# A change to a kernel

A Trainium2 kernel in Tile for eight cores. Each change is traced through the code before it is run; then its result is given, and at the end why.

## The inputs

From the reference program:

~~~python
kernel_name = 'mk_prb_d1_jaxref_r8_42e1d9'
~~~

The reference program's inputs, by name, type and shape, before any split over the cores:

~~~text
L0_attn_hidden_states: bfloat16 [1, 1024, 512]
L0_attn_in_proj_w: bfloat16 [18560, 512]
L0_attn_conv_w: bfloat16 [10240, 1, 4]
L0_attn_conv_b: bfloat16 [10240]
L0_attn_dt_bias: bfloat16 [128]
L0_attn_A_log: bfloat16 [128]
L0_attn_D: bfloat16 [128]
L0_attn_norm_w: bfloat16 [8192]
L0_attn_out_proj_w: bfloat16 [512, 8192]
L0_ffn_weight: bfloat16 [512, 512]
L0_ffn_bias: bfloat16 [512]
L0_ffn_weight_scale: bfloat16 [512, 16, 1]
L0_ffn_weight_zp: bfloat16 [512, 16, 1]
~~~

## The kernel

This version passes the check below.

~~~python
from contextlib import ExitStack
import numpy as np
import ml_dtypes
import concourse.bass as bass
import concourse.tile as tile
from concourse import mybir
F32 = mybir.dt.float32
BF = mybir.dt.bfloat16
ALU = mybir.AluOpType
ACT = mybir.ActivationFunctionType
S, HID, NH, HD, CH = 1024, 512, 16, 64, 1024
NC = 8
PRE = "L0_attn_"
GROUPS = [list(range(8))]
C8 = ("core_a", "core_b", "hbm")
MAGIC = 12582912.0
def input_shard_spec():
    return {
        "L0_attn_dt_bias": (C8,),
        "L0_attn_A_log": (C8,),
        "L0_attn_D": (C8,),
        "L0_attn_norm_w": (C8,),
        "L0_attn_out_proj_w": (None, C8),
        "L0_ffn_weight": (None, C8),
        "L0_ffn_weight_scale": (None, C8, None),
        "L0_ffn_weight_zp": (None, C8, None),
    }
def _tables():
    p = np.arange(128)
    q = p % 32
    s, hp = q // 4, q % 4
    i = np.arange(128)
    f = np.zeros((128, 12 + 128 * 3 + 64), np.float32)
    for k in range(4):
        step = (hp == k) * 1.0 - (hp == k - 1) * 1.0
        f[:, 4 + k] = step * (s < 3)
        f[:, 8 + k] = step * ((s >= 3) & (s < 6))
    f[:, 12:140] = p[:, None] == i
    f[:, 140:268] = p[:, None] <= i
    f[:, 268:396] = p[:, None] > i
    f[:, 396:460] = (p % 64)[:, None] == np.arange(64)
    return f
def kernel(tc, ins, outs):
    nc = tc.nc
    out = outs[0]
    x_d = ins[PRE + "hidden_states"][0]
    w_d = ins[PRE + "in_proj_w"]
    cw_d = ins[PRE + "conv_w"]
    cb_d = ins[PRE + "conv_b"]
    dtb_d = ins[PRE + "dt_bias"]
    al_d = ins[PRE + "A_log"]
    D_d = ins[PRE + "D"]
    nw_d = ins[PRE + "norm_w"]
    wo_d = ins[PRE + "out_proj_w"]
    fw_d = ins["L0_ffn_weight"]
    fb_d = ins["L0_ffn_bias"]
    fs_d = ins["L0_ffn_weight_scale"]
    fz_d = ins["L0_ffn_weight_zp"]
    pid = nc.partition_id()
    v, g, sc, te, sy = nc.vector, nc.gpsimd, nc.scalar, nc.tensor, nc.sync
    ET = mybir.EngineType
    ALL = {ET.PE, ET.Activation, ET.DVE, ET.Pool, ET.SP}
    tab_d = nc.inline_tensor(_tables(), "tab")
    eye_d = nc.inline_tensor(np.eye(128).astype(ml_dtypes.bfloat16), "eye")
    ea_d = nc.dram_tensor("ea_scratch", [NC, NH, 128], BF)
    with ExitStack() as es:
        es.enter_context(tc.manual_schedule(engines=ALL))
        cp = es.enter_context(tc.sbuf_pool(name="const", bufs=1))
        pp = es.enter_context(tc.psum_pool(name="ps", bufs=4))
        ps1 = ExitStack()
        pe_ = ps1.enter_context(tc.psum_pool(name="pse", bufs=1))
        e1 = ExitStack()
        ep = e1.enter_context(tc.sbuf_pool(name="early", bufs=1))
        x_sb = ep.tile([128, NC, HID], BF, name="x_sb")
        WT = cp.tile([128, 4, 2320], BF, name="WT")
        WoT = cp.tile([128, 8, 512], BF, name="WoT")
        tab = ep.tile([128, 460], F32, name="tab_sb")
        dtb = ep.tile([128, 16], BF, name="dtb")
        alog = ep.tile([128, 16], BF, name="alog")
        Dbc = ep.tile([128, 16], BF, name="Dbc")
        cw = ep.tile([128, 10, 4], BF, name="cw")
        cb = ep.tile([128, 2], BF, name="cb")
        nw = ep.tile([128, 8], BF, name="nw")
        cbz = cp.tile([128, 512], BF, name="cbz")
        xr = ep.tile([128, NC, 64], BF, name="xr")
        fw = ep.tile([128, 4, 64], BF, name="fw")
        fs = ep.tile([128, 4, 2], BF, name="fs")
        fz = ep.tile([128, 4, 2], BF, name="fz")
        fb = ep.tile([65, 512], BF, name="fb")
        U = cp.tile([128, 10, S + 4], BF, name="U")
        Rt = ep.tile([128, NC, 128], BF, name="Rt")
        nhalf = cp.tile([128, NC], F32, name="nhalf")
        cwf = cw_d[:, 0, :]
        idb = cp.tile([128, 128], BF, name="idb")
        g.dma_start(out=idb[:], in_=eye_d[:])
        for e, c in ((sy, 0), (sc, 1), (sy, 2), (sc, 3)):
            e.dma_start(out=x_sb[:, c, :], in_=x_d[c * 128 : (c + 1) * 128, :])
        for c in range(4, 8, 2):
            sc.dma_start(out=x_sb[:, c : c + 2, :], in_=x_d[c * 128 : (c + 2) * 128, :].rearrange("(c p) k -> p c k", p=128))
        sc.preload_act_table_set("natural_log_exp_and_others")
        sc.dma_start(out=dtb[:], in_=dtb_d[:].partition_broadcast(128))
        sc.dma_start(out=alog[:], in_=al_d[:].partition_broadcast(128))
        sc.dma_start(out=tab[:], in_=tab_d[:])
        sy.dma_start_transpose(out=WT[:, :, 16:144], in_=w_d[bass.ds(pid * 128 + 16384, 128), :])
        sy.dma_start_transpose(out=WT[:, :, 0:16], in_=w_d[bass.ds(pid * 16 + 18432, 16), :])
        sy.dma_start_transpose(out=WT[:, :, 144:272], in_=w_d[bass.ds(pid * 128 + 17408, 128), :])
        for t in range(2):
            sy.dma_start_transpose(out=WT[:, :, 272 + 512 * t : 784 + 512 * t], in_=w_d[bass.ds(pid * 1024 + 8192 + 512 * t, 512), :])
        sy.dma_start(out=cw[:, 0:8, :], in_=cwf[bass.ds(pid * 1024, 1024), :].rearrange("(t p) k -> p t k", p=128))
        sy.dma_start(out=cw[:, 8, :], in_=cwf[bass.ds(pid * 128 + 8192, 128), :])
        sy.dma_start(out=cw[:, 9, :], in_=cwf[bass.ds(pid * 128 + 9216, 128), :])
        sy.dma_start(out=cb[:, 0:1], in_=cb_d[bass.ds(pid * 128 + 8192, 128)].rearrange("(p o) -> p o", o=1))
        sy.dma_start(out=cb[:, 1:2], in_=cb_d[bass.ds(pid * 128 + 9216, 128)].rearrange("(p o) -> p o", o=1))
        sy.dma_start(out=xr[:], in_=x_d[:, bass.ds(pid * 64, 64)].rearrange("(c p) k -> p c k", p=128))
        sy.dma_start(out=fw[:], in_=fw_d[:, :].rearrange("(t p) k -> p t k", p=128))
        sy.dma_start(out=fs[:], in_=fs_d[:, :, 0].rearrange("(t p) k -> p t k", p=128))
        sy.dma_start(out=fz[:], in_=fz_d[:, :, 0].rearrange("(t p) k -> p t k", p=128))
        sy.dma_start(out=fb[64:65, :], in_=fb_d[:].rearrange("(o n) -> o n", o=1))
        sy.dma_start(out=Dbc[:], in_=D_d[:].partition_broadcast(128))
        sy.dma_start(out=nw[:], in_=nw_d[:].rearrange("(t p) -> p t", p=128))
        g.memset(cbz[:], 0.0)
        g.memset(Rt[:], 0.0)
        g.memset(U[:, :, 0:4], 0.0)
        cbx = cb_d[bass.ds(pid * 1024, 1024)].rearrange("(t r k) -> r t k", r=2, k=64)
        for r in range(2):
            sy.dma_start(out=cbz[64 * r : 64 * r + 1, :].rearrange("p (t k) -> p t k", k=64), in_=cbx[r : r + 1])
        sy.dma_start_transpose(out=WT[:, :, 1296:2320], in_=w_d[bass.ds(pid * 1024, 1024), :])
        sy.dma_start_transpose(out=WoT[:], in_=wo_d[:, :])
        idf, trif, slow, id64 = tab[:, 12:140], tab[:, 140:268], tab[:, 268:396], tab[:, 396:460]
        id64b = ep.tile([128, 64], BF, name="id64b")
        selA = ep.tile([128, 4, 128], BF, name="selA")
        selB = ep.tile([128, 4, 128], BF, name="selB")
        maskneg = ep.tile([128, 128], BF, name="maskneg")
        ones_col = cp.tile([128, 1], BF, name="ones_col")
        ones_blk = cp.tile([128, 128], BF, name="ones_blk")
        onesf = ep.tile([128, 128], F32, name="onesf")
        v.memset(nhalf[:], -0.5)
        v.memset(onesf[:], 1.0)
        v.memset(ones_col[:], 1.0)
        v.memset(ones_blk[:], 1.0)
        xnT = cp.tile([128, 4, S], BF, name="xnT")
        mv = ep.tile([128, NC, 2], F32, name="mv")
        rs = ep.tile([128, NC], F32, name="rs")
        ve = ep.tile([128, NC], F32, name="ve")
        Aneg = ep.tile([128, 16], F32, name="Aneg")
        cols = [272 + 128 * t for t in range(8)] + [16, 144]
        def inproj(half, t, eng):
            pu = pp.tile([128, 512], F32, name="pu", tag="mm")
            for k in range(4):
                te.matmul(pu[:], WT[:, k, cols[t] : cols[t] + 128], xnT[:, k, half * 512 : half * 512 + 512], start=k == 0, stop=k == 3)
            o = U[:, t, 4 + half * 512 : 4 + half * 512 + 512]
            if eng == "a":
                sc.copy(o, pu[:])
            else:
                v.tensor_copy(o, pu[:])
        def stats(c):
            st = ep.tile([128, 6], F32, name="st", bufs=4)
            v.bn_stats(st[:], x_sb[:, c, :])
            v.bn_aggr(mv[:, c, :], st[:])
        def rstds(a, b):
            v.tensor_scalar(ve[:, a:b], mv[:, a:b, 1], 1e-5, None, ALU.add)
            g.tensor_tensor(rs[:, a:b], ve[:, a:b], nhalf[:, a:b], ALU.pow)
        def norm(c):
            xn = ep.tile([128, HID], BF, name="xn", bufs=3)
            v.tensor_scalar(xn[:], x_sb[:, c, :], mv[:, c, 0:1], rs[:, c : c + 1], ALU.subtract, ALU.mult)
            pt = pp.tile([128, 4, 128], BF, name="pt", tag="mm")
            for k in range(4):
                te.transpose(pt[:, k, :], xn[:, k * 128 : (k + 1) * 128], idb[:])
            sc.copy(xnT[:, :, c * 128 : (c + 1) * 128], pt[:])
        wps = pp.tile([128, 128], F32, name="wps", tag="mm")
        for i in range(90):
            te.matmul(wps[:], ones_blk[:], ones_blk[:], start=True, stop=True)
        u = ep.tile([128, NC, 16], F32, name="u")
        dt = ep.tile([128, NC, 16], F32, name="dt")
        lnd = ep.tile([128, NC, 16], F32, name="lnd")
        a = ep.tile([128, NC, 16], F32, name="a")
        b16 = [128, 4, 16]
        R = ep.tile([128, S], BF, name="R")
        V = ep.tile([128, 2, 128], F32, name="V")
        V1 = ep.tile([128, 2, 128], F32, name="V1")
        def dtA(half):
            hc = slice(4 * half, 4 * half + 4)
            pdt = pp.tile([128, 4, 16], F32, name="pdt", tag="mm")
            for q in range(4):
                c = 4 * half + q
                for k in range(4):
                    te.matmul(pdt[:, q, :], xnT[:, k, c * 128 : (c + 1) * 128], WT[:, k, 0:16], start=k == 0 and q == 0, stop=k == 3 and q == 3)
            v.tensor_tensor(u[:, hc], pdt[:], dtb[:].unsqueeze(1).to_broadcast(b16), ALU.add)
            v.scalar_tensor_tensor(dt[:, hc], u[:, hc], -1.0, u[:, hc], ALU.mult, ALU.min)
            sc.activation(dt[:, hc], dt[:, hc], ACT.Exp)
            sc.activation(dt[:, hc], dt[:, hc], ACT.Ln, bias=1.0)
        def dtB(half):
            hc = slice(4 * half, 4 * half + 4)
            v.scalar_tensor_tensor(dt[:, hc], u[:, hc], 0.0, dt[:, hc], ALU.max, ALU.add)
            v.tensor_scalar(lnd[:, hc], dt[:, hc], 1e-19, None, ALU.max)
            v.scalar_tensor_tensor(a[:, hc], dt[:, hc], -1.0, Aneg[:].unsqueeze(1).to_broadcast(b16), ALU.mult, ALU.mult)
            sc.activation(lnd[:, hc], lnd[:, hc], ACT.Ln)
        def split(half):
            hc = slice(4 * half, 4 * half + 4)
            vs = slice(64 * half, 64 * half + 64)
            pa = pp.tile([128, 64], F32, name="pa", tag="mm")
            te.matmul(pa[:], trif, a[:, hc].rearrange("p c h -> p (c h)"), start=True, stop=True)
            Rx = Rt[:, hc].rearrange("p c (r z) -> p (c r) z", r=4)
            Rs = Rx[:, :, 0:24].rearrange("p x (w j q) -> p x w j q", w=2, j=3)
            Vx = V[:, :, vs].rearrange("p w (x q) -> p x w q", q=4)
            Vy = V1[:, :, vs].rearrange("p w (x q) -> p x w q", q=4)
            v.tensor_copy(V[:, 0, vs], pa[:])
            v.tensor_tensor(V[:, 1, vs], lnd[:, hc].rearrange("p c h -> p (c h)"), V[:, 0, vs], ALU.subtract)
            v.tensor_copy(Rs[:, :, :, 0, :], Vx)
            v.tensor_tensor(Vy, Vx, Rs[:, :, :, 0, :], ALU.subtract)
            v.tensor_copy(Rs[:, :, :, 1, :], Vy)
            v.tensor_tensor(Rs[:, :, :, 2, :], Vy, Rs[:, :, :, 1, :], ALU.subtract)
            sc.activation(Rx[:, :, 24:28], V[:, 0, vs].rearrange("p (x q) -> p x q", q=4), ACT.Exp)
        def rows(half):
            pR = pp.tile([128, 4, 128], BF, name="pR", tag="mm")
            for q in range(4):
                te.transpose(pR[:, q, :], Rt[:, 4 * half + q, :], idb[:])
            v.tensor_copy(R[:, half * 512 : half * 512 + 512], pR[:].rearrange("p a b -> p (a b)"))
        stats(0)
        stats(1)
        rstds(0, 2)
        stats(2)
        stats(3)
        rstds(2, 4)
        for c in range(4):
            norm(c)
        sc.activation(Aneg[:], alog[:], ACT.Exp)
        stats(4)
        stats(5)
        rstds(4, 6)
        inproj(0, 8, "a")
        dtA(0)
        stats(6)
        inproj(0, 9, "a")
        dtB(0)
        stats(7)
        rstds(6, 8)
        inproj(0, 0, "a")
        norm(4)
        norm(5)
        norm(6)
        split(0)
        norm(7)
        g.tensor_copy(selA[:], tab[:, 4:8].unsqueeze(2).to_broadcast([128, 4, 128]))
        g.tensor_copy(selB[:], tab[:, 8:12].unsqueeze(2).to_broadcast([128, 4, 128]))
        v.tensor_scalar(maskneg[:], slow, -1e30, None, ALU.mult)
        inproj(0, 1, "a")
        dtA(1)
        inproj(0, 2, "a")
        rows(0)
        dtB(1)
        inproj(0, 3, "a")
        rfs = ep.tile([128, 4, 2], F32, name="rfs")
        v.reciprocal(rfs[:], fs[:])
        E = cp.tile([128, NC, 16, 128], BF, name="E")
        pEs = {}
        def estep(half, hp):
            if hp == 0:
                pEs[half] = pe_.tile([128, 4, 4, 128], F32, name="pE")
                for r in range(4):
                    te.matmul(pEs[half][:, r], idb[:], maskneg[:].unsqueeze(1).to_broadcast([128, 4, 128]), start=True, stop=False)
            pE = pEs[half]
            for r in range(4):
                rr = slice(32 * r, 32 * r + 32)
                te.matmul(pE[:, r].rearrange("p a b -> p (a b)"), selA[rr, hp, :], R[rr, half * 512 : half * 512 + 512], start=False, stop=False, skip_group_check=hp > 0)
            for q in range(4):
                c = half * 4 + q
                for r in range(4):
                    rr = slice(32 * r, 32 * r + 32)
                    te.matmul(pE[:, r, q, :], R[rr, c * 128 : c * 128 + 128], selB[rr, hp, :], start=False, stop=hp == 0 and q == 3, skip_group_check=hp > 0)
            sc.activation(E[:, half * 4 : half * 4 + 4, hp::4, :].rearrange("p q r i -> p r q i"), pE[:], ACT.Exp)
        cbf = cp.tile([128, 2], F32, name="cbf")
        diag = cp.tile([128, 8, 4, 64], BF, name="diag")
        diagB = cp.tile([128, 2, 4, 128], BF, name="diagB")
        DI = cp.tile([128, 16, 128], BF, name="DI")
        d1, d2 = [128, 8, 128], [128, 32, 64]
        q32 = ep.tile([128, 4, 2, 32], F32, name="q32")
        dq = ep.tile([128, 4, 64], BF, name="dq")
        b3 = [128, 8, 32]
        q3 = q32[:].rearrange("p t a b -> p (t a) b")
        fs3 = fs[:].rearrange("p t a -> p (t a)").unsqueeze(2).to_broadcast(b3)
        fz3 = fz[:].rearrange("p t a -> p (t a)").unsqueeze(2).to_broadcast(b3)
        rf3 = rfs[:].rearrange("p t a -> p (t a)").unsqueeze(2).to_broadcast(b3)
        xrT = ep.tile([65, S], BF, name="xrT")
        dqT = ep.tile([65, 512], BF, name="dqT")
        xrn = ep.tile([128, NC, 64], BF, name="xrn")
        b64 = [128, NC, 64]
        g.tensor_tensor(xrn[:], xr[:], mv[:, :, 0:1].to_broadcast(b64), ALU.subtract)
        g.tensor_tensor(xrn[:], xrn[:], rs[:].unsqueeze(2).to_broadcast(b64), ALU.mult)
        g.memset(xrT[64:65, :], 1.0)
        g.tensor_tensor(q3, fw[:].rearrange("p t (a b) -> p (t a) b", a=2), rf3, ALU.mult)
        g.tensor_tensor(q3, q3, fz3, ALU.add)
        g.tensor_scalar(q3, q3, MAGIC, None, ALU.add)
        g.tensor_scalar(q3, q3, -MAGIC, 0.0, ALU.add, ALU.max)
        g.tensor_scalar(q3, q3, 15.0, None, ALU.min)
        g.tensor_tensor(q3, q3, fz3, ALU.subtract)
        g.tensor_tensor(dq[:].rearrange("p t (a b) -> p (t a) b", a=2), q3, fs3, ALU.mult)
        g.tensor_copy(id64b[:], id64)
        g.tensor_tensor(
            diagB[:].rearrange("p t k i -> p (t k) i"), idb[:].unsqueeze(1).to_broadcast(d1),
            cw[:, 8:10, :].rearrange("p t k -> p (t k)").unsqueeze(2).to_broadcast(d1), ALU.mult)
        g.tensor_tensor(
            diag[:].rearrange("p t k i -> p (t k) i"), id64b[:].unsqueeze(1).to_broadcast(d2),
            cw[:, 0:8, :].rearrange("p t k -> p (t k)").unsqueeze(2).to_broadcast(d2), ALU.mult)
        g.tensor_tensor(
            DI[:], idb[:].unsqueeze(1).to_broadcast([128, 16, 128]), Dbc[:].unsqueeze(2).to_broadcast([128, 16, 128]), ALU.mult)
        for t in range(8):
            g.tensor_tensor(WoT[:, t, :], WoT[:, t, :], nw[:, t : t + 1].to_broadcast([128, 512]), ALU.mult)
        pre = cp.tile([128, NC, 512], BF, name="pre")
        def ffn_t():
            pq = pp.tile([64, 4, 128], BF, name="pq", tag="mm")
            for t in range(4):
                te.transpose(pq[:, t, :], dq[:, t, :], idb[:])
            v.tensor_copy(dqT[0:64, :], pq[:].rearrange("p a b -> p (a b)"))
            v.tensor_scalar(dqT[64:65, :], fb[64:65, :], 0.125, None, ALU.mult)
            pr = pp.tile([64, NC, 128], BF, name="pr", tag="mm")
            for c in range(NC):
                te.transpose(pr[:, c, :], xrn[:, c, :], idb[:])
            v.tensor_copy(xrT[0:64, :], pr[:].rearrange("p a b -> p (a b)"))
        def ffn(c):
            pf = pp.tile([128, 512], F32, name="pf", tag="mm")
            te.matmul(pf[:], xrT[:, c * 128 : c * 128 + 128], dqT[:], start=True, stop=True)
            v.scalar_tensor_tensor(pre[:, c, :], x_sb[:, c, :], 0.125, pf[:], ALU.mult, ALU.add)
        def stash():
            for r in range(4):
                sy.dma_start(
                    out=ea_d[:, 4 * r : 4 * r + 4, :].rearrange("c h i -> h c i"),
                    in_=eA[32 * r : 32 * r + 4, :].rearrange("p (c i) -> p c i", c=NC),
                )
        def stash():
            for r in range(4):
                sy.dma_start(
                    out=ea_d[:, 4 * r : 4 * r + 4, :].rearrange("c h i -> h c i"),
                    in_=R[32 * r + 24 : 32 * r + 28, :].rearrange("p (c i) -> p c i", c=NC),
                )
        estep(0, 0)
        split(1)
        inproj(0, 4, "v")
        inproj(0, 5, "a")
        estep(0, 1)
        rows(1)
        stash()
        v.tensor_copy(cbf[:], cb[:])
        inproj(0, 6, "v")
        inproj(0, 7, "a")
        estep(0, 2)
        inproj(1, 8, "v")
        inproj(1, 9, "a")
        estep(0, 3)
        inproj(1, 0, "v")
        inproj(1, 1, "a")
        estep(1, 0)
        inproj(1, 2, "v")
        inproj(1, 3, "a")
        estep(1, 1)
        ffn_t()
        inproj(1, 4, "a")
        ffn(0)
        ffn(1)
        estep(1, 2)
        inproj(1, 5, "a")
        ffn(2)
        ffn(3)
        estep(1, 3)
        ffn(4)
        inproj(1, 6, "v")
        ffn(5)
        ffn(6)
        inproj(1, 7, "v")
        ffn(7)
        e1.close()
        ps1.close()
        py = es.enter_context(tc.psum_pool(name="psy", bufs=2, reuse_waits="tile"))
        sp = es.enter_context(tc.sbuf_pool(name="scan", bufs=2, reuse_waits="tile"))
        BT = cp.tile([128, S], BF, name="BT")
        CT = cp.tile([128, S], BF, name="CT")
        Bk = cp.tile([128, NC, 128], BF, name="Bk")
        sz = cp.tile([128, 8, S], BF, name="sz")
        Xs, Ms, Mos, ebs, xsds, ygs, sqs, yps, ms_ = {}, {}, {}, {}, {}, {}, {}, {}, {}
        St = {0: None}
        groups = [(0, 1, 2, 3), (4, 5, 6), (7,)]
        def loadeb(c):
            if 0 < c < NC:
                ebs[c] = sp.tile([128, 16, 128], BF, name="eb")
                sy.dma_start(out=ebs[c][:], in_=ea_d[c].partition_broadcast(128))
        def convbc(q):
            qs = slice(q * 256, q * 256 + 256)
            for tb, dst in ((0, BT), (1, CT)):
                pc = pp.tile([128, 256], F32, name="pc", tag="mm")
                for k in range(4):
                    te.matmul(pc[:], diagB[:, tb, k, :], U[:, 8 + tb, q * 256 + k + 1 : q * 256 + k + 257], start=k == 0, stop=k == 3)
                sc.activation(dst[:, qs], pc[:], ACT.Silu, bias=cbf[:, tb : tb + 1])
        def bk(q):
            pb = pp.tile([128, 2, 128], BF, name="pb", tag="mm")
            for e in range(2):
                te.transpose(pb[:, e, :], BT[:, q * 256 + e * 128 : q * 256 + e * 128 + 128], idb[:])
            v.tensor_copy(Bk[:, 2 * q : 2 * q + 2, :], pb[:])
        def convx(c):
            pc = py.tile([128, 2, 8, 64], F32, name="pcx", tag="cv", bufs=1)
            for r in range(2):
                rr = slice(64 * r, 64 * r + 64)
                te.matmul(pc[:, r].rearrange("p a b -> p (a b)"), ones_blk[rr, :], cbz[rr, :], start=True, stop=False)
            for t in range(8):
                for k in range(4):
                    for r in range(2):
                        rr = slice(64 * r, 64 * r + 64)
                        te.matmul(pc[:, r, t, :], U[rr, t, c * 128 + k + 1 : c * 128 + k + 129], diag[rr, t, k, :], start=False, stop=k == 3 and t == 7)
            X = sp.tile([128, 8, 2, 64], BF, name="X", bufs=3)
            sc.activation(X[:].rearrange("p t r k -> p r t k"), pc[:], ACT.Silu)
            Xs[c] = X[:].rearrange("p t r k -> p (t r) k")
        def gate(c):
            cs = slice(c * 128, c * 128 + 128)
            for b in range(2):
                pz = pp.tile([128, 4, 128], F32, name="pz", tag="mm")
                for e in range(4):
                    t = 4 * b + e
                    for k in range(4):
                        te.matmul(pz[:, e, :], WT[:, k, 1296 + t * 128 : 1424 + t * 128], xnT[:, k, cs], start=k == 0 and e == 0, stop=k == 3 and e == 3)
                sc.activation(sz[:, 4 * b : 4 * b + 4, cs], pz[:], ACT.Silu)
        def xdecay(c):
            if c < NC - 1:
                xsds[c] = sp.tile([128, 16, 64], BF, name="xsd")
                g.tensor_tensor(xsds[c][:], Xs[c], E[:, c, :, 127:128].to_broadcast([128, 16, 64]), ALU.mult)
        def mix(c):
            cs = slice(c * 128, c * 128 + 128)
            pg = pp.tile([128, 128], F32, name="pg", tag="mm")
            te.matmul(pg[:], BT[:, cs], CT[:, cs], start=True, stop=True)
            Gm = sp.tile([128, 128], BF, name="Gm")
            sc.copy(Gm[:], pg[:])
            Ms[c] = sp.tile([128, 16, 128], BF, name="M")
            v.tensor_tensor(Ms[c][:], E[:, c], Gm[:].unsqueeze(1).to_broadcast([128, 16, 128]), ALU.mult)
        def mixd(c):
            v.tensor_tensor(Ms[c][:], Ms[c][:], DI[:], ALU.add)
        def mixo(c):
            Mos[c] = sp.tile([128, 16, 128], BF, name="Mo")
            v.tensor_tensor(Mos[c][:], ebs[c][:], CT[:, c * 128 : c * 128 + 128].unsqueeze(1).to_broadcast([128, 16, 128]), ALU.mult)
        def ymm(c):
            cs = slice(c * 128, c * 128 + 128)
            X, yg = Xs[c], sp.tile([128, 8, 128], BF, name="yg")
            ygs[c] = yg
            nm = 2 if c > 0 else 1
            for b in range(2):
                ps = py.tile([128, 4, 128], F32, name="psy", tag="y")
                for q in range(4):
                    for m in range(nm):
                        for e in range(2):
                            h = b * 8 + q * 2 + e
                            o = ps[64 * e : 64 * e + 64, q, :]
                            lhs = St[c][:, h, :] if m else X[:, h, :]
                            rhs = Mos[c][:, h, :] if m else Ms[c][:, h, :]
                            te.matmul(o, lhs, rhs, start=q == 0 and m == 0, stop=q == 3 and m == nm - 1)
                v.tensor_tensor(yg[:, 4 * b : 4 * b + 4, :], ps[:], sz[:, 4 * b : 4 * b + 4, cs], ALU.mult)
            sqs[c] = sp.tile([128, 8, 128], BF, name="sq")
            if c == NC - 1:
                for b in range(2):
                    sc.activation(sqs[c][:, 4 * b : 4 * b + 4], yg[:, 4 * b : 4 * b + 4], ACT.Square)
            else:
                sc.activation(sqs[c][:], yg[:], ACT.Square)
        def sdecay(c):
            if 0 < c < NC - 1:
                Sd = sp.tile([128, 16, 64], BF, name="Sd")
                g.tensor_tensor(Sd[:], St[c][:], ebs[c][:, :, 127:128].to_broadcast([128, 16, 64]), ALU.mult)
                return Sd
        def state(c, Sd):
            if c == NC - 1:
                return
            Sn = sp.tile([128, 16, 64], BF, name="Sn")
            for b in range(2):
                pst = pp.tile([128, 8, 64], F32, name="pst", tag="mm")
                te.matmul(pst[:].rearrange("p a b -> p (a b)"), Bk[:, c, :], xsds[c][:, 8 * b : 8 * b + 8, :].rearrange("p a b -> p (a b)"), start=True, stop=True)
                if c > 0:
                    v.tensor_tensor(Sn[:, 8 * b : 8 * b + 8, :], pst[:], Sd[:, 8 * b : 8 * b + 8, :], ALU.add)
                else:
                    v.tensor_copy(Sn[:, 8 * b : 8 * b + 8, :], pst[:])
            St[c + 1] = Sn
        def norms(c):
            pss = pp.tile([128, 1], F32, name="pss", tag="mm")
            for t in range(8):
                te.matmul(pss[:], sqs[c][:, t, :], ones_col[:], start=t == 0, stop=t == 7)
            rstd = sp.tile([128, 1], F32, name="rstd")
            v.tensor_scalar(rstd[:], pss[:], 1.0 / 1024, 1e-5, ALU.mult, ALU.add)
            g.tensor_tensor(rstd[:], rstd[:], nhalf[:, 0:1], ALU.pow)
            ms_[c] = rstd
        def proj(c):
            po = pp.tile([128, 512], F32, name="po", tag="mm")
            for t in range(8):
                if c == NC - 1 and t == 4:
                    norms(c)
                te.matmul(po[:], ygs[c][:, t, :], WoT[:, t, :], start=t == 0, stop=t == 7)
            return po
        def proj_out(c, po):
            gi = [i for i in range(3) if c in groups[i]][0]
            if c == groups[gi][0]:
                yps[gi] = sp.tile([128, len(groups[gi]), 512], BF, name="yp%d" % gi, bufs=1)
            o = yps[gi][:, c - groups[gi][0], :]
            if c == NC - 1:
                v.scalar_tensor_tensor(o, po[:], ms_[c][:], pre[:, c, :], ALU.mult, ALU.add)
            else:
                t = sp.tile([128, 512], F32, name="pos")
                sc.activation(t[:], po[:], ACT.Copy, scale=ms_[c][:])
                g.tensor_tensor(o, t[:], pre[:, c, :], ALU.add)
        exs = {}
        def fold(gi):
            yp, n = yps[gi], len(groups[gi])
            red = sp.tile([128, 64 * n], BF, name="red%d" % gi, bufs=1)
            fin = sp.tile([128, 8, 64 * n], BF, name="fin%d" % gi, bufs=1)
            ctx = tc.collective(replica_groups=GROUPS, sems=2, shared_outs=[red[:], fin[:]], shared_ins=[yp[:]])
            cc = ctx.__enter__()
            inc = cc.remote_dma_broadcast_einops(
                red[:], yp[:].rearrange("p c (s k) -> p (c s) k", k=64).rearrange("p (s c) k -> p s (c k)", s=8), remote_sem=cc.sems[0], reduce="R p S f -> S p f", op=ALU.add)
            exs[gi] = (ctx, cc, inc, red, fin)
        def gather(gi):
            yp, n, c0 = yps[gi], len(groups[gi]), groups[gi][0]
            ctx, cc, inc, red, fin = exs[gi]
            cc.wait_inc(cc.sems[0], inc, acquire=[red[:]], acquire_for_writing=[yp[:]])
            inc = cc.remote_dma_broadcast_einops(
                fin[:], red[:], remote_sem=cc.sems[1], repeat="R p f -> S p R f")
            cc.wait_inc(cc.sems[1], inc, acquire=[fin[:]])
            ctx.__exit__(None, None, None)
            fv = fin[:].rearrange("p r f -> p (r f)").rearrange("p (c k) -> p c k", c=n)
            sy.dma_start(out=out[0, c0 * 128 : (c0 + n) * 128, :].rearrange("(c p) k -> p c k", p=128), in_=fv)
        loadeb(1)
        loadeb(2)
        convbc(0)
        convx(0)
        mix(0)
        xdecay(0)
        mixd(0)
        bk(0)
        gate(0)
        convx(1)
        for c in range(NC):
            q, e = c // 2 + 1, c % 2
            if c > 0:
                norms(c - 1)
            Sd = sdecay(c)
            if c > 0:
                loadeb(c + 2)
            if c + 1 < NC:
                xdecay(c + 1)
                mix(c + 1)
            if c > 0:
                proj_out(c - 1, proj(c - 1))
            state(c, Sd)
            ymm(c)
            if c + 1 < NC:
                mixd(c + 1)
                mixo(c + 1)
            if q < 4:
                if e == 0:
                    convbc(q)
                if e == 1:
                    bk(q)
                convx(c + 2)
            if c + 1 < NC:
                gate(c + 1)
            if c == 4:
                fold(0)
            if c == 5:
                gather(0)
            if c == 7:
                fold(1)
        po = proj(NC - 1)
        proj_out(NC - 1, po)
        gather(1)
        fold(2)
        gather(2)
~~~

## The check

Each version is built for the chip and then run in the instruction-level simulator with its race detector on. The run must end, and the outputs must be finite and agree with the reference within bounds. A version can fail by a data race, a semaphore race, a deadlock, NaN or inf, wrong values, a read of memory that it has not written, or a refusal by the build. The simulator fills memory that was never written with NaN and refuses most reads of bytes that still belong to an earlier tile. Tile gives a tile its slot at its first write; tiles of one tag take their slots in the order in which the code first writes them, while other ready work may be reordered; a deadlock over slots is found when the kernel is built. The race detector takes semaphore waits and drains, with what follows from them, as order. Queue order serves between TensorE's matmuls and transposes, except in the row-tile case below; on another engine it does not order a compute instruction's write after an earlier compute instruction's read, whatever the distance. It also counts as data races, when nothing orders them, two engines on one PSUM bank and 32-partition quadrant, reads included; two matmuls from different row tiles of one tiling mode into one bank and quadrant; and two Pool instructions in which different Q7 cores both read or both write the same 16 partitions, the cores being counted from each operand's start partition. A wait on an engine's compute instruction covers its earlier compute instructions. Most reads of SBUF or PSUM bytes last written under another tensor's name are refused, padding included.

## Change 1, to the kernel above

~~~diff
--- before.py
+++ after.py
@@ -146,8 +146,9 @@
         cols = [272 + 128 * t for t in range(8)] + [16, 144]
         def inproj(half, t, eng):
             pu = pp.tile([128, 512], F32, name="pu", tag="mm")
-            for k in range(4):
-                te.matmul(pu[:], WT[:, k, cols[t] : cols[t] + 128], xnT[:, k, half * 512 : half * 512 + 512], start=k == 0, stop=k == 3)
+            for n, w in ((0, 256), (256, 256)) if half == 0 and t == 8 else ((0, 512),):
+                for k in range(4):
+                    te.matmul(pu[:, n : n + w], WT[:, k, cols[t] : cols[t] + 128], xnT[:, k, half * 512 + n : half * 512 + n + w], start=k == 0, stop=k == 3)
             o = U[:, t, 4 + half * 512 : 4 + half * 512 + 512]
             if eng == "a":
                 sc.copy(o, pu[:])
@@ -161,14 +162,14 @@
             v.tensor_scalar(ve[:, a:b], mv[:, a:b, 1], 1e-5, None, ALU.add)
             g.tensor_tensor(rs[:, a:b], ve[:, a:b], nhalf[:, a:b], ALU.pow)
         def norm(c):
-            xn = ep.tile([128, HID], BF, name="xn", bufs=3)
+            xn = ep.tile([128, HID], BF, name="xn", bufs=4)
             v.tensor_scalar(xn[:], x_sb[:, c, :], mv[:, c, 0:1], rs[:, c : c + 1], ALU.subtract, ALU.mult)
             pt = pp.tile([128, 4, 128], BF, name="pt", tag="mm")
             for k in range(4):
                 te.transpose(pt[:, k, :], xn[:, k * 128 : (k + 1) * 128], idb[:])
             sc.copy(xnT[:, :, c * 128 : (c + 1) * 128], pt[:])
         wps = pp.tile([128, 128], F32, name="wps", tag="mm")
-        for i in range(90):
+        for i in range(70):
             te.matmul(wps[:], ones_blk[:], ones_blk[:], start=True, stop=True)
         u = ep.tile([128, NC, 16], F32, name="u")
         dt = ep.tile([128, NC, 16], F32, name="dt")
@@ -224,32 +225,29 @@
         rstds(2, 4)
         for c in range(4):
             norm(c)
-        sc.activation(Aneg[:], alog[:], ACT.Exp)
         stats(4)
         stats(5)
         rstds(4, 6)
-        inproj(0, 8, "a")
-        dtA(0)
         stats(6)
-        inproj(0, 9, "a")
-        dtB(0)
         stats(7)
         rstds(6, 8)
-        inproj(0, 0, "a")
+        inproj(0, 8, "a")
+        sc.activation(Aneg[:], alog[:], ACT.Exp)
+        dtA(0)
+        inproj(0, 9, "a")
         norm(4)
         norm(5)
+        dtB(0)
+        inproj(0, 0, "a")
+        split(0)
+        inproj(0, 1, "a")
+        v.tensor_scalar(maskneg[:], slow, -1e30, None, ALU.mult)
+        rows(0)
+        inproj(0, 2, "a")
         norm(6)
-        split(0)
         norm(7)
         g.tensor_copy(selA[:], tab[:, 4:8].unsqueeze(2).to_broadcast([128, 4, 128]))
         g.tensor_copy(selB[:], tab[:, 8:12].unsqueeze(2).to_broadcast([128, 4, 128]))
-        v.tensor_scalar(maskneg[:], slow, -1e30, None, ALU.mult)
-        inproj(0, 1, "a")
-        dtA(1)
-        inproj(0, 2, "a")
-        rows(0)
-        dtB(1)
-        inproj(0, 3, "a")
         rfs = ep.tile([128, 4, 2], F32, name="rfs")
         v.reciprocal(rfs[:], fs[:])
         E = cp.tile([128, NC, 16, 128], BF, name="E")
@@ -334,10 +332,13 @@
                     in_=R[32 * r + 24 : 32 * r + 28, :].rearrange("p (c i) -> p c i", c=NC),
                 )
         estep(0, 0)
+        dtA(1)
+        inproj(0, 3, "v")
+        inproj(0, 4, "a")
+        dtB(1)
+        estep(0, 1)
         split(1)
-        inproj(0, 4, "v")
-        inproj(0, 5, "a")
-        estep(0, 1)
+        inproj(0, 5, "v")
         rows(1)
         stash()
         v.tensor_copy(cbf[:], cb[:])
@@ -490,33 +491,40 @@
             return po
         def proj_out(c, po):
             gi = [i for i in range(3) if c in groups[i]][0]
-            if c == groups[gi][0]:
+            if gi not in yps:
                 yps[gi] = sp.tile([128, len(groups[gi]), 512], BF, name="yp%d" % gi, bufs=1)
             o = yps[gi][:, c - groups[gi][0], :]
-            if c == NC - 1:
+            if c >= NC - 2:
                 v.scalar_tensor_tensor(o, po[:], ms_[c][:], pre[:, c, :], ALU.mult, ALU.add)
             else:
                 t = sp.tile([128, 512], F32, name="pos")
                 sc.activation(t[:], po[:], ACT.Copy, scale=ms_[c][:])
                 g.tensor_tensor(o, t[:], pre[:, c, :], ALU.add)
-        exs = {}
-        def fold(gi):
-            yp, n = yps[gi], len(groups[gi])
-            red = sp.tile([128, 64 * n], BF, name="red%d" % gi, bufs=1)
-            fin = sp.tile([128, 8, 64 * n], BF, name="fin%d" % gi, bufs=1)
-            ctx = tc.collective(replica_groups=GROUPS, sems=2, shared_outs=[red[:], fin[:]], shared_ins=[yp[:]])
+        ex = {}
+        def open_exchange(gs):
+            reds = {i: sp.tile([128, 64 * len(groups[i])], BF, name="red%d" % i, bufs=1) for i in gs}
+            fins = {i: sp.tile([128, 8, 64 * len(groups[i])], BF, name="fin%d" % i, bufs=1) for i in gs}
+            for i in gs:
+                if i not in yps:
+                    yps[i] = sp.tile([128, len(groups[i]), 512], BF, name="yp%d" % i, bufs=1)
+            ctx = tc.collective(
+                replica_groups=GROUPS, sems=2 * len(gs), shared_outs=[t[:] for i in gs for t in (reds[i], fins[i])], shared_ins=[yps[i][:] for i in gs])
             cc = ctx.__enter__()
-            inc = cc.remote_dma_broadcast_einops(
-                red[:], yp[:].rearrange("p c (s k) -> p (c s) k", k=64).rearrange("p (s c) k -> p s (c k)", s=8), remote_sem=cc.sems[0], reduce="R p S f -> S p f", op=ALU.add)
-            exs[gi] = (ctx, cc, inc, red, fin)
-        def gather(gi):
-            yp, n, c0 = yps[gi], len(groups[gi]), groups[gi][0]
-            ctx, cc, inc, red, fin = exs[gi]
-            cc.wait_inc(cc.sems[0], inc, acquire=[red[:]], acquire_for_writing=[yp[:]])
-            inc = cc.remote_dma_broadcast_einops(
-                fin[:], red[:], remote_sem=cc.sems[1], repeat="R p f -> S p R f")
-            cc.wait_inc(cc.sems[1], inc, acquire=[fin[:]])
-            ctx.__exit__(None, None, None)
+            for n, i in enumerate(gs):
+                ex[i] = (ctx, cc, cc.sems[2 * n], cc.sems[2 * n + 1], reds[i], fins[i])
+        inc = {}
+        def fold(i):
+            ctx, cc, s0, s1, red, fin = ex[i]
+            src = yps[i][:].rearrange("p c (s k) -> p (c s) k", k=64).rearrange("p (s c) k -> p s (c k)", s=8)
+            inc[i] = cc.remote_dma_broadcast_einops(red[:], src, remote_sem=s0, reduce="R p S f -> S p f", op=ALU.add)
+        def gather(i):
+            ctx, cc, s0, s1, red, fin = ex[i]
+            cc.wait_inc(s0, inc[i], acquire=[red[:]], acquire_for_writing=[yps[i][:]])
+            inc[i] = cc.remote_dma_broadcast_einops(fin[:], red[:], remote_sem=s1, repeat="R p f -> S p R f")
+        def store(i):
+            ctx, cc, s0, s1, red, fin = ex[i]
+            n, c0 = len(groups[i]), groups[i][0]
+            cc.wait_inc(s1, inc[i], acquire=[fin[:]])
             fv = fin[:].rearrange("p r f -> p (r f)").rearrange("p (c k) -> p c k", c=n)
             sy.dma_start(out=out[0, c0 * 128 : (c0 + n) * 128, :].rearrange("(c p) k -> p c k", p=128), in_=fv)
         loadeb(1)
@@ -555,13 +563,20 @@
             if c + 1 < NC:
                 gate(c + 1)
             if c == 4:
+                open_exchange([0])
                 fold(0)
             if c == 5:
                 gather(0)
+                store(0)
+                ex[0][0].__exit__(None, None, None)
             if c == 7:
+                open_exchange([1, 2])
                 fold(1)
         po = proj(NC - 1)
         proj_out(NC - 1, po)
         gather(1)
         fold(2)
         gather(2)
+        store(1)
+        store(2)
+        ex[1][0].__exit__(None, None, None)
~~~

### Trace

1. The diff, in order.
 - `inproj`: for half 0, t 8, the matmul runs as two 256-column groups in one `pu` bank.
 - `norm`: `xn` bufs go from 3 to 4. The warm-up loop goes from 90 to 70 matmuls.
 - Early schedule: `stats(6)`, `stats(7)`, `rstds(6, 8)`, `Aneg`, `dtA(0)`, `dtB(0)`, `split(0)`, `rows(0)`, `maskneg` and some `inproj` calls are reordered.
 - `dtA(1)`, `dtB(1)`, `inproj(0, 3..5)` move among `estep(0, 0)` and `estep(0, 1)`; two evacuation engines change.
 - `proj_out`: `yps` is created only if absent, and chunk 6 takes the VectorE form.
 - `fold`/`gather` become `open_exchange`, `fold`, `gather`, `store`. Groups 1 and 2 share one collective with four semaphores, opened at c == 7.

2. Does the second group's `start` damage the first 256 columns of `pu`? Group one covers columns 0:256 with k 0..3. Group two has start at k 0 on 256:512. The Trainium skill's PSUM page says `first_mm` clears written-bits over the bank, not data, and group one adds nothing afterwards. `xnT` slices 0:256 and 256:512 come from `norm(0..3)`. The single copy reads all 512 columns after both. Closed.

3. `xn` grows by 1 KiB in the early pool, which closes before the scan pool opens. The warm-up tile `wps` is never read, so 70 trips change no value.

4. Does every moved early read follow its writer? `rstds(6, 8)` follows `stats(6)` and `stats(7)`; `norm(6)` and `norm(7)` come later. `Aneg` is written before `dtB(0)` reads it. `dtB(0)` writes `a` and `lnd` before `split(0)`, which writes `Rt` half 0 before `rows(0)` transposes it to `R[:, 0:512]`. `maskneg`, `selA`, `selB` and `R` are ready before `estep(0, 0)`. `dtA(1)` reads `xnT` columns 512:1024, complete after `norm(7)`. `dtB(1)`, `split(1)`, `rows(1)`, `stash()` follow in that order. Each dependency goes backwards in the code.

5. Are all half-0 projections still present? The order is 8, 9, 0, 1, 2, then 3 on VectorE, 4 on ScalarE, 5 on VectorE, 6 on VectorE, 7 on ScalarE. All ten appear once. Both evacuation engines can read PSUM.

6. Can the four `mm` slots deadlock? A middle trip: pdt, pu(9), pt(4), pt(5), then pu(0) takes the slot of pdt, whose reader `v.tensor_tensor(u...)` is issued earlier in the code. pt(4) needs `xn` from VectorE, which follows that add. ScalarE takes dt Exp/Ln, copy 9, copies 4 and 5, then the `lnd` Ln. All consumers stand before the slot's next producer. `pE` holds four banks and `mm` four, eight in all. No cycle.

7. `proj_out` for c 6: VectorE reads `po` in PSUM, with `pre` and `ms_[6]` in SBUF, so one PSUM tensor input. `yps[1]` exists from c 4. Chunks 4 and 5 are written by Pool, chunk 6 by VectorE in loop trip 7. `open_exchange([1, 2])` stands at the end of that trip, so `yps[1]` is complete at its opening.

8. The scan pool has the same names: yp0..2, red0..2, fin0..2, each bufs 1. No growth. The semaphore indices for groups 1 and 2 are 0, 1 and 2, 3, each with one transfer and one `wait_inc`, so no two increments share one. Group 0 opens at c 4, before which chunks 0..3 were written in trips 1..4, and exits at c 5. This matches the earlier sequence.

9. Who writes `yps[2]`, and when, relative to the opening? At c == 7, `if i not in yps:` creates it, and `shared_ins=[yps[i][:] for i in gs]` hands it to the collective before any write. Its only writer is `proj_out(NC - 1, po)`, after `ctx.__enter__()` and after `fold(1)`. In the earlier code the entry for every group followed the write of its `yp`.

10. Does it matter that the entry precedes the write? `fold` uses `reduce="R p S f -> S p f", op=ALU.add` into `red`, and no line zeroes `red`. Eight cores adding into an unwritten `red` could not give finite sums, so the printed shape suggests one sum over eight source copies, reading the other cores' `yp`. The argument `acquire_for_writing=[yp]` on the wait for that transfer fits: `yp` is free only when the transfer's readers are done. How the builder realises it is left out.

11. Does some later signal order core A's read of core B's `yps[2]` after B's write? B's order is: enter, `fold(1)`, `proj(7)`, `proj_out(7)`, wait on semaphore 0 in `gather(1)`, `fold(2)`. A issues `fold(2)` after its wait on semaphore 0. That semaphore counts `fold(1)` transfers, all issued before `yps[2]` is written anywhere. `gather(1)` sends on semaphore 1, whose wait is in `store(1)`, after `fold(2)` and `gather(2)`. So A's `fold(2)` follows no event printed after B's `proj_out(7)`.

12. Would a purely local read close it? If `fold(2)` read only the local tile, the VectorE write to `yps[2]` precedes the DMA in the code and Tile's access tracking would order it. That reading leaves the eight-way sum into an unwritten `red` unexplained. The Trainium skill's overview says engines meet only through semaphores.

13. The tail: `store(1)` and `store(2)` each wait on their own semaphore before the store DMA reads `fin`, then one exit. No index error appears.

14. Weighing: the early reorder and the split bank hold. The one weak place is `yps[2]`, shared at entry and written after it, with no later printed signal to peers before `fold(2)`. The forecast is an unordered write and remote read of `yps[2]`, a data race; a ready signal sent by the transfer itself, in unseen code, would make it a pass.

Verdict before the run: it fails with a data race (chance of passing: 42 in 100).

### Result

The version failed with a data race.

~~~text
concourse.bass_interp.WorkerRaceCondition: Worker process crashed during simulation: 1 (exit code 1), 2 (exit code 1), 3 (exit code 1), 4 (exit code 1), 5 (exit code 1), 6 (exit code 1), 7 (exit code 1), 8 (exit code 1)
Worker 1 raised bass_rust.RaceCondition: Multi-core race on yp2_2381: prior op issued by core 0, current op issued by core 2 (detected on core 0)
READ(yp2_2381) without proper synchronization with prior op WRITE(yp2_2381) which is core 0 DVE instruction #145, but this READ is only synchronized with core 0 DVE instructions through #141.
Prior Instruction I-2406 : DVE TensorScalarPtr wait:S[Pool_88]>=58 out=[dt.bfloat16@yp2_2381_set:[[512, 128], [1, 512]]] in=[dt.float32@po_2385_set:[[512, 128], [1, 512]], dt.float32@rstd_2399_set:[[1, 128], [1, 1]], dt.bfloat16@pre_472_set+3584:[[4096, 128], [1, 512]]] op0=AluOpType.mult reverse0=False op1=AluOpType.add reverse1=False apply_transpose=False is_tensor_scalar_addr=False is_scalar_tensor_tensor=True is_tensor_tensor_scan=False negate_second_output=False  update:S[DVE_88]++1 layer=timed_kernel
Current Instruction I-2409 :  PL RemoteDMABroadcastHostgenTriggerAnt wait:S[DVE_88]>=145 out=[dt.bfloat16@red2_2378_set:[[64, 128], [1, 64]]] in=[dt.bfloat16@yp2_2381_set:[[512, 128], [1, 512]]] contiguous_bytes=128 remote_sem=105 remote_sem_name=collective_4_88 local_sem_update=SyncUpdate(sync_type='semaphore', id=129, ant_name='DMAHOSTGEN2_88', update_mode='sem-add-imm', update_value=16, update_reg=None) src_stride_d=128 src_stride_i=262144 src_stride_j=0 dst_stride_s=0 dst_stride_i=262144 dst_stride_j=0 dim_i=128 dim_j=1 dst_shared=False cce=1 cce_dtype=6 replica_group_size=8 port_peer_only [cut]
Prior Instruction Traceback:
File "kernel.py", line 576, in kernel
proj_out(NC - 1, po)
File "kernel.py", line 498, in proj_out
v.scalar_tensor_tensor(o, po[:], ms_[c][:], pre[:, c, :], ALU.mult, ALU.add)
~~~

## Trying a fix

Steps 9, 11 and 14 found it. Core 0's DVE #145, I-2406, writes `yp2_2381` through `proj_out`; core 2's reducing read, I-2409, is synchronized only through #141. Opening after `proj_out(NC - 1, po)` puts the shared entry behind every source write and keeps one collective.

~~~diff
--- before.py
+++ after.py
@@ -570,9 +570,8 @@
                 store(0)
                 ex[0][0].__exit__(None, None, None)
-            if c == 7:
-                open_exchange([1, 2])
-                fold(1)
         po = proj(NC - 1)
         proj_out(NC - 1, po)
+        open_exchange([1, 2])
+        fold(1)
         gather(1)
         fold(2)
~~~

Both `yps[1]` and `yps[2]` are now written before the entry at which the cores announce their shared buffers, as for group 0. Tile sizes, names and the four semaphores stay the same, and each semaphore still carries one transfer. The remaining risk is a fault in the joint tail, `gather(2)`, the two stores or the exit, which the race stopped short of showing. `fold(1)` now starts after the last projection. Chance of passing: 88 in 100.

The patched version passed the check.

The run confirms that opening after `proj_out(NC - 1, po)` removes the race and that the joint tail passes; the patched version was not run on a chip. The patch cures the fault and keeps one collective for groups 1 and 2. That the entry announces the buffers is a guess at left-out code. The patch gives up `fold(1)` before `proj(NC - 1)`, more order than group 1 needs. Separate collectives would give up the shared entry instead.

## Why change 1 failed

The rule that decides the case is settled from the tools' source: a broadcast with `reduce=` is a pull, in which each receiver reads all 8 cores' sources. Every peer must therefore know that a core has written its source. Before the change each group's collective was entered in `fold`, after its `yp` was written.

On a chip (not run) the hazard is real: no printed signal holds core 2's pull behind core 0's write, and the Trainium skill's architecture overview calls unsynchronised access to the same memory a real hazard. A core that lags could have bytes read that it has not yet written.

The trace in hindsight. Steps 9 to 11 decided it: `yps[2]` is shared at entry and written afterwards, and no later signal tells the peers of that write before `fold(2)`.

Step 11 gives one wrong reason and makes one false statement. "A issues `fold(2)` after its wait on semaphore 0" treats `wait_inc` as a wait, but by default it executes nothing; it gates later uses of `red1` and writes of `yps[1]`. What waits is the send in `gather(1)`, which reads `red1` and stands before `fold(2)` in the code. "all issued before `yps[2]` is written anywhere" is false across cores: on its own core I-2406 waits for Pool's `rstd`, which `norms(7)` puts after `fold(1)` in Pool's code, but no printed line holds the write behind a slower core's `fold(1)`.

Step 1 miscounts: three evacuation engines change, those of `inproj(0, 3)`, `inproj(0, 4)` and `inproj(0, 5)`, not two. The failure does not turn on it.

Step 10's pull was inferred from the printed arguments, the builder's code being left out; the message confirms it, with core 2 reading core 0's `yp2`. That settles step 12's local reading and step 14's doubt about a ready signal sent by the transfer itself. The patched version moves the opening behind the write and passes, which agrees with steps 9 to 11.

To carry over. When several exchanges are merged under one collective, check that each source in `shared_ins` is fully written before the collective is entered, or that a later signal tells every peer of the write before its pull, because a `reduce=` broadcast reads the peers' sources and a local wait covers only this core's write.
